# A change to a kernel

A Trainium2 kernel in raw Bass. Each change is traced through the code before it is run; then its result is given, and at the end why.

## The inputs

From the reference program:

~~~python
kernel_name = 'mk_gnn_preln_d4_gnn_r32_dc3f7c'
~~~

The reference program's inputs, by name, type and shape:

~~~text
x: float32 [50000, 96]
src: int32 [50000]
dst: int32 [50000]
edge_attr_32: float32 [50000, 32]
edge_attr_96: float32 [50000, 96]
edge_weight: float32 [50000]
L0_gnn_Wq: float32 [96, 96]
L0_gnn_bq: float32 [96]
L0_gnn_Wk: float32 [96, 96]
L0_gnn_bk: float32 [96]
L0_gnn_We: float32 [96, 96]
L0_gnn_be: float32 [96]
L0_gnn_Wv: float32 [96, 96]
L0_gnn_bv: float32 [96]
L1_gnn_mW1: float32 [128, 96]
L1_gnn_mb1: float32 [96]
L1_gnn_mW2: float32 [96, 96]
L1_gnn_mb2: float32 [96]
L1_gnn_gW1: float32 [128, 96]
L1_gnn_gb1: float32 [96]
L1_gnn_gW2: float32 [96, 1]
L1_gnn_gb2: float32 [1]
L1_gnn_uW1: float32 [192, 96]
L1_gnn_ub1: float32 [96]
L1_gnn_uW2: float32 [96, 96]
L1_gnn_ub2: float32 [96]
L1_gnn_ln_g: float32 [96]
L1_gnn_ln_b: float32 [96]
L3_gnn_W: float32 [96, 96]
L3_gnn_b: float32 [96]
~~~

## The kernel

This version passes the check below. Parts that the changes do not touch are left out, as marked.

~~~python
from contextlib import ExitStack
import concourse.bass as bass
from concourse import mybir
P = 128
N = 50000
D = 96
HEADS = 8
HD = D // HEADS
ED = 32
CH = -(-N // (P * 8)) * 8
J = 8
NB = CH // J
# ... lines 13 to 16 left out
OF = [len(range(h, NB, K)) for h in range(K)]
GB = K
ROWS = P * CH
# ... lines 20 to 22 left out
CHS = CH + J
SLOTS = P * CHS
# ... lines 25 to 30 left out
FAR = 1048576.0
WZ = D + HEADS
# ... lines 33 to 38 stand in the diff
ALU = mybir.AluOpType
ACT = mybir.ActivationFunctionType
# ... lines 41 to 45 left out
        self.first, self.base, self.n = 0, 0, 0
    def loop(self):
        self.first, self.n = self.n, 0
    def step(self, index):
        self.base, self.n = index * self.per_step + self.first, 0
    def add(self, ins):
        ins.then_inc(self.sem, 1)
        self.n += 1
    def settle(self):
        self.eng.wait_ge(self.sem, self.base + self.n)
    def do(self, ins):
        self.add(ins)
        self.settle()
# ... lines 59 to 62 left out
        self.pair, self.base = pair, [0] * K
# ... lines 64 to 67 left out
    def close(self, of, passes=1):
# ... lines 69 to 81 left out
    first = 1 - (-max(lags)) // K
# ... lines 83 to 109 left out
def program(nc, x, src, dst, edge_attr_32, edge_attr_96, edge_weight,
            Wq, bq, Wk, bk, We, be, Wv, bv,
            mW1, mb1, mW2, mb2, gW1, gb1, gW2, gb2, uW1, ub1, uW2, ub2, ln_g, ln_b, W3, b3, out):
    V, A, T, G = nc.vector, nc.scalar, nc.tensor, nc.gpsimd
    outer = ExitStack()
    def dram(name, rows, width):
        return nc.dram_tensor(name, [rows, width], F32, kind="Internal").ap()
    kv_t = dram("kv_t", ROWS, KW)
    hd_t = dram("hd_t", ROWS, D)
    e_t = dram("e_t", ROWS, D)
    xd_t = dram("xd_t", ROWS, D)
    hT_t = dram("hT_t", D, NB * TURN)
    h1_t = dram("h1_t", ROWS + SLOTS, D)
    u0_t = dram("u0_t", SLOTS, D)
    agg0_t = dram("agg0_t", ROWS, WZ)
    agg1_t = dram("agg1_t", ROWS, D)
    x1s_t = dram("x1s_t", SLOTS, D)
# ... lines 127 to 133 stand in the diff
    e96_tail = dram("e96_tail", CH, D)
    e32_tail = dram("e32_tail", CH, ED)
    out_tail = dram("out_tail", CH, D)
    with outer:
        def sb(name, shape, dt=F32, ctx=outer):
            return ctx.enter_context(nc.sbuf_tensor(name, shape, dt))
        def ps(name, shape, ctx):
            return ctx.enter_context(nc.psum_tensor(name, shape, F32))
        s_stream = [Stream([nc.alloc_semaphore(name=f"gathered{k}_{h}") for h in range(K)]) for k in range(3)]
# ... lines 143 to 159 left out
        def cols(t, b):
            return t[:, bass.ds(b * J, J)]
        def rows_of(table, first, b):
            return table[first:first + ROWS, :].rearrange("(p j) d -> p j d", p=P)[:, bass.ds(b * J, J), :]
        def slots_of(table, first, b):
            return table[first:first + SLOTS, :].rearrange("(p j) d -> p j d", p=P)[:, bass.ds(b * J, J), :]
# ... lines 166 to 184 left out
        B = sb("B", [P, P])
        src_i = sb("src_i", [P, CH], I32)
        scan = sb("scan", [P, CH, 3])
        out_e = sb("out_e", [P, CHS], I32)
        row_e = sb("row_e", [P, CH], I32)
        kc_e = sb("kc_e", [P, CHS, 5])
# ... lines 191 to 197 stand in the diff
        idx_s = sb("idx_s", [P, K, J], I32)
        F = sb("F", [P, WZ])
# ... lines 200 to 234 left out
        seg = sb("seg", [P, CH, WP], F32, nodes)
# ... lines 236 to 259 left out
        def ln_norm(act, b, xin, to, rn, s_rn, func, w=J):
# ... lines 261 to 264 left out
        def gather_rows(act, n, h, index, b, s_ix, s_free):
            s_free.wait(act, h, 16 * J * n)
            A.copy(idx_s[:, h, :], cols(index, b)).then_inc(s_ix, 1)
        def gathers(table, to, h, done):
            G.sem_inc(s_turn_p)
            for j in range(J):
                G.indirect_dma_start(out=to(j), out_offset=None, in_=table,
                                     in_offset=bass.IndirectOffsetOnAxis(ap=idx_s[:, h, j:j + 1], axis=0)
                                     ).then_inc(done, 16)
# ... lines 274 to 287 left out
        with ExitStack() as ph:
# ... lines 289 to 298 left out
            row_f = sb("row_f", [P, CH], F32, ph)
# ... lines 300 to 451 left out
        with ExitStack() as p0:
# ... lines 453 to 462 left out
            s_x, s_g, s_st, s_sh, s_sx = (quad("n0_x_in"), s_stream[0], quad("n0_stored"), quad("n0_h_stored"),
                                          quad("n0_own_stored"))
            s_ix, s_mv, s_sd, s_rn, s_h, s_tp, s_tc, s_kf, s_kd, s_one = map(sem, (
# ... lines 466 to 469 left out
            with nc.Block() as block:
# ... lines 471 to 534 left out
                def _(act):
# ... lines 536 to 543 left out
                    def norm(b, n, h):
# ... lines 545 to 552 left out
                        last.then_inc(s_h, 1)
                    def turned(b, n, h):
                        after(act, s_kf, 4 * b - 12)
                        act.wait_ge(s_st[h], 32 * n)
                        for g in range(2):
                            after(act, s_tp, 2 * b + g + 1)
                            A.copy(hT[0:D, h, g, :], tp[h % 2][g][0:D, :]).then_inc(s_tc, 1)
# ... lines 560 to 562 left out
                def _(dve):
# ... lines 564 to 566 left out
                    def stats(b, n, h):
                        dve.wait_ge(s_x[h], 48 * (n + 1))
                        s_g.wait(dve, h, 16 * J * (n + 1))
# ... lines 570 to 584 left out
                    def copy(b, n, h):
                        dve.wait_ge(s_st[h], 32 * n)
                        for i in range(4):
                            after(dve, s_kf, 4 * b + i + 1)
                            V.tensor_copy(kv[:, h, 2 * i:2 * i + 2, WP:KW], kb[i][:]).then_inc(s_kd, 1)
# ... lines 590 to 592 left out
        with ExitStack() as p0:
# ... lines 594 to 602 left out
            yx = sb("d1_yx", [P, K, J, 2 * D], F32, p0)
# ... lines 604 to 613 left out
            s_ea, s_ht, s_h0, s_x, s_se, s_st, s_sc = (
# ... lines 615 to 624 left out
            with nc.Block() as block:
                @block.sync
                def _(sp):
# ... lines 628 to 637 left out
                    def load_h0(b, n, h):
# ... lines 639 to 641 left out
                        sp.dma_start(h0[:, h], rows_of(h1_t, 0, b)).then_inc(s_h0[h], 16)
# ... lines 643 to 645 left out
                    def store_e(b, n, h):
# ... lines 647 to 649 left out
                        sp.dma_start(rows_of(e_t, 0, b), ee[:, h]).then_inc(s_se[h], 16)
                    def store(b, n, h):
# ... lines 652 to 664 stand in the diff
                    def step(b, n, h):
                        after(pool, s_sl, 2 * b + 2)
                        pool.sem_inc(s_turn_p)
                        for j in range(J):
                            G.indirect_dma_start(
                                out=kv_t.rearrange("r (a w) -> (r a) w", w=WP),
                                out_offset=bass.IndirectOffsetOnAxis(ap=idx_s[:, h, j:j + 1], axis=0),
# ... lines 672 to 674 left out
                    for h in range(K):
                        s_sc.wait(pool, h, 16 * J * OF[h])
# ... lines 677 to 715 left out
                def _(act):
                    def slots(b, n, h):
                        s_sc.wait(act, h, 16 * J * n)
                        A.copy(idx_s[:, h, :], cols(seg_i, b)).then_inc(s_sl, 1)
                        A.copy(seg_s[:, h], cols(seg, b)).then_inc(s_sl, 1)
                    def turned(g):
                        def run(b, n, h):
                            after(act, s_eo[g], b - 1)
                            after(act, s_te[g], b + 1)
                            A.copy(eaT[0:D, h % 2, g, :], te[g][0:D, :]).then_inc(s_tc[g], 1)
# ... lines 726 to 732 left out
                        return run
                    def norm(b, n, h):
# ... lines 735 to 741 stand in the diff
                           (4, lambda b, n, h: ln_root(act, b, mv2[:, h], rn2[:, h], s_mv2, s_sd2)),
                           (3, norm), (0, gelu(0)), (-3, slots), (4, norm2), (-1, gelu(1)),
                           (2, lambda b, n, h: ln_root(act, b, mv[:, h], rn[:, h], s_mv, s_sd)), (0, turned(1)))
                @block.vector
                def _(dve):
# ... lines 747 to 756 left out
                    def add(g):
                        def run(b, n, h):
                            c = slice(4 * g, 4 * g + 4)
                            after(dve, s_ln, b - 3)
                            dve.wait_ge(s_h0[h], 16 * (n + 1))
                            after(dve, s_po[g], b + 1)
                            V.tensor_tensor(hs[:, h, c, :], h0[:, h, c, :], po[g][:], ALU.add).then_inc(s_hs[g], 1)
                        return run
# ... lines 765 to 774 left out
                    def update(b, n, h):
                        own3.step(b)
                        after(dve, s_ln, b + 1)
                        own3.do(V.tensor_tensor(ln[:, h], ln[:, h], r_all[:, 0:1, :].to_broadcast([P, J, D]), ALU.mult))
# ... lines 779 to 785 stand in the diff
                        after(dve, s_rn2, b - 3)
                        after(dve, s_mv2, b)
                        ln_stats(dve, own4, b, yx[:, h, :, D:2 * D], st[:, 1], mv2[:, h], s_mv2)
# ... lines 789 to 794 left out
        s_sc.close(OF)
        hand_over()
        with ExitStack() as p1:
# ... lines 798 to 802 left out
            g_ = sb("e0_g", [P, K, J, WZ], F32, p1)
# ... lines 804 to 823 left out
            s_hd, s_e, s_x, s_g, s_ss, s_sh = (
# ... lines 825 to 829 left out
            s_ix, s_ms, s_pe, s_ke, s_rs, s_sc, s_ex, s_rd, s_s, s_rz, s_ho, s_x1, s_xb, s_mv, s_sd, s_rn, s_h = map(sem, (
# ... lines 831 to 838 left out
            with nc.Block() as block:
                @block.sync
                def _(sp):
                    def load_hd(b, n, h):
# ... lines 843 to 845 left out
                        sp.dma_start(hd[:, h % 2], rows_of(hd_t, 0, b)).then_inc(s_hd[h], 16)
                    def load_e(b, n, h):
                        after(sp, s_rs, b - 3)
                        sp.sem_inc(s_turn_s)
                        sp.dma_start(ee[:, h], rows_of(e_t, 0, b)).then_inc(s_e[h], 16)
                    def load_x(b, n, h):
# ... lines 852 to 855 left out
                        sp.dma_start(xs[:, h], rows_of(xd_t, 0, b)).then_inc(s_x[h], 16)
                    def store_sums(b, n, h):
                        after(sp, s_s, b + 1)
                        sp.sem_inc(s_turn_s)
                        sp.dma_start(rows_of(agg0_t, 0, b), S[:, h]).then_inc(s_ss[h], 16)
                    def store_xb(b, n, h):
                        after(sp, s_xb, b + 1)
                        sp.sem_inc(s_turn_s)
                        sp.dma_start(slots_of(x1s_t, 0, b), xb[:, h % 2]).then_inc(s_sb[h % 2], 16)
                    def store_h(b, n, h):
                        after(sp, s_h, b + 1)
                        sp.sem_inc(s_turn_s)
                        sp.dma_start(slots_of(h1_t, ROWS, b), hh[:, h]).then_inc(s_sh[h], 16)
                    def store_u(b, n, h):
# ... lines 870 to 873 left out
                        sp.dma_start(slots_of(u0_t, 0, b), us[:, h % 2]).then_inc(s_su[h % 2], 16)
# ... lines 875 to 883 left out
                def _(pool):
# ... lines 885 to 890 left out
                    for h in range(K):
                        pool.wait_ge(s_ss[h], 16 * OF[h])
# ... lines 893 to 987 left out
                def _(dve):
# ... lines 989 to 998 left out
                    def keys(b, n, h):
                        s_g.wait(dve, h, 16 * J * (n + 1))
# ... lines 1001 to 1020 left out
                    def messages(b, n, h):
                        after(dve, s_s, b - 3)
                        after(dve, s_ex, b + 1)
                        V.tensor_tensor(heads(g_[:, h, :, 0:D]), heads(gk[:, h, :, WP + D:KW]),
                                        per_head(g_[:, h, :, D:WZ]), ALU.mult).then_inc(s_rd, 1)
# ... lines 1026 to 1049 left out
                    def add(b, n, h):
                        dve.wait_ge(s_x[h], 16 * (n + 1))
                        after(dve, s_h, b - 3)
                        after(dve, s_xb, b - 3)
                        V.tensor_tensor(x1[:, h], ho[:], xs[:, h], ALU.add).then_inc(s_x1, 1)
# ... lines 1055 to 1094 left out
        with ExitStack() as p3:
            xe = sb("e1_x", [P, K, J, ED + D], F32, p3)
            xT = sb("e1_xT", [P, 2, 2, 4 * P], F32, p3)
            mT = sb("e1_mT", [D + 1, 2, 2, 4 * P], F32, p3)
            gT = sb("e1_gT", [D + 1, 2, 2, 4 * P], F32, p3)
            gate = sb("e1_gate", [P, K, J, 1], F32, p3)
            g_ = sb("e1_g", [P, K, J, D], F32, p3)
            S = sb("e1_S", [P, K, J, D], F32, p3)
            u0 = sb("e1_u0", [P, K, J, D], F32, p3)
            ur = sb("e1_ur", [P, K, J, D], F32, p3)
            uT = sb("e1_uT", [D + 1, 2, 2, 4 * P], F32, p3)
            h1 = sb("e1_h1", [P, K, J, D], F32, p3)
            xb = sb("e1_xb", [P, K, J, D], F32, p3)
            hs = sb("e1_h", [P, K, J, D], F32, p3)
            ln = sb("e1_ln", [P, K, J, D], F32, p3)
            x2 = sb("e1_x2", [P, K, J, D], F32, p3)
            y0 = sb("e1_y0", [P, K, J, D], F32, p3)
            st = sb("e1_st", [P, 2, J, 6], F32, p3)
            mv = sb("e1_mv", [P, K, J, 2], F32, p3)
            rn = sb("e1_rn", [P, K, 3, J], F32, p3)
            mv2 = sb("e1_mv2", [P, K, J, 2], F32, p3)
            rn2 = sb("e1_rn2", [P, K, 3, J], F32, p3)
            tp = ps("e1_tp", [P, 4 * P], p3)
            pm = ps("e1_pm", [P, 4 * P], p3)
            pg = ps("e1_pg", [P, 4 * P], p3)
            po = [ps(f"e1_po{g}", [P, 4, D + 1], p3) for g in range(2)]
            pu = ps("e1_pu", [P, 4 * P], p3)
            pv = [ps(f"e1_pv{g}", [P, 4, D], p3) for g in range(2)]
            s_e, s_g, s_ss, s_u, s_h1, s_xb, s_st = (
# ... lines 1124 to 1127 left out
            s_ix, s_ms, s_s, s_tp, s_tc, s_pm, s_pg, s_mt, s_gt = map(sem, (
# ... lines 1129 to 1136 left out
            with nc.Block() as block:
                @block.sync
                def _(sp):
# ... lines 1140 to 1142 left out
                    def load_u(b, n, h):
                        after(sp, s_pr, b - 3)
                        sp.sem_inc(s_turn_s)
                        sp.dma_start(u0[:, h], slots_of(u0_t, 0, b)).then_inc(s_u[h], 16)
                    def load_h1(b, n, h):
# ... lines 1148 to 1150 left out
                        sp.dma_start(h1[:, h], slots_of(h1_t, ROWS, b)).then_inc(s_h1[h], 16)
                    def load_xb(b, n, h):
                        after(sp, s_x2, b - 3)
                        sp.sem_inc(s_turn_s)
                        sp.dma_start(xb[:, h], slots_of(x1s_t, 0, b)).then_inc(s_xb[h], 16)
                    def store_sums(b, n, h):
                        after(sp, s_s, b + 1)
                        sp.sem_inc(s_turn_s)
                        sp.dma_start(rows_of(agg1_t, 0, b), S[:, h]).then_inc(s_ss[h], 16)
                    def store(b, n, h):
                        after(sp, s_y0, b + 1)
# ... lines 1162 to 1168 stand in the diff
                    for h in range(K):
                        sp.wait_ge(s_st[h], 32 * OFX[h])
                @block.gpsimd
                def _(pool):
                    def step(b, n, h):
                        after(pool, s_ix, b + 1)
                        after(pool, s_tp, 2 * b - 6)
                        gathers(h1_t, lambda j: xe[:, h, j, ED:ED + D], h, s_g[h])
                    def first_rows():
                        for h in range(K):
                            pool.wait_ge(s_ss[h], 16 * OF[h])
                        G.indirect_dma_start(out=Z[:, 0:D], out_offset=None, in_=agg1_t,
                                             in_offset=bass.IndirectOffsetOnAxis(ap=idx_f[:], axis=0)
                                             ).then_inc(s_single, 16)
                    def hidden(b, n, h):
# ... lines 1184 to 1187 left out
                        G.tensor_tensor(ur[:, h, 0:w], S[:, h, 0:w], u0[:, h, 0:w], ALU.add).then_inc(s_pr, 1)
# ... lines 1189 to 1192 left out
                def _(pe):
                    pe.wait_ge(s_one, 3)
                    def turn(g):
                        def run(b, n, h):
                            if g == 0:
                                pe.wait_ge(s_e[h], 48 * (n + 1))
                                s_g.wait(pe, h, 16 * J * (n + 1))
# ... lines 1200 to 1251 left out
                def _(act):
                    def slots(b, n, h):
                        gather_rows(act, n, h, row_e, b, s_ix, s_g)
                    def masks(b, n, h):
                        after(act, s_s, b - 3)
                        A.copy(scan_s[:, h], cols(scan, b)).then_inc(s_ms, 1)
                    def turned(g):
                        def run(b, n, h):
# ... lines 1260 to 1262 left out
                            A.copy(xT[:, h % 2, g, :], tp[:]).then_inc(s_tc, 1)
# ... lines 1264 to 1297 left out
                    def norm2(b, n, h):
                        act.wait_ge(s_st[h], 32 * n)
                        after(act, s_rn2, b + 1)
                        for j in range(tiles(b, HALF)):
                            last = A.activation(y0[:, h, j, :], x2[:, h, j, :], ACT.Relu,
# ... lines 1303 to 1309 left out
                def _(dve):
                    own, own2, own3, own4, own5, own6, first = (
                        Own(dve, s_own, J - 1), Own(dve, s_own2, 1), Own(dve, s_own3, 1),
                        Own(dve, s_own4, 1), Own(dve, s_own5, 1), Own(dve, s_own6, 3), Own(dve, s_v))
                    V.memset(mT[D:D + 1], 1.0).then_inc(s_one, 1)
# ... lines 1315 to 1320 stand in the diff
                            after(dve, s_s, b - 3)
                            after(dve, s_th[g], b + 1)
                            V.scalar_tensor_tensor(out=g_[:, h, c, :], in0=gate[:, h, c, :].to_broadcast([P, 4, D]),
# ... lines 1324 to 1350 left out
                    def add(g):
                        def run(b, n, h):
                            w = tiles(b, 4)
                            c = slice(4 * g, 4 * g + w)
                            after(dve, s_ln, b - 3)
                            dve.wait_ge(s_h1[h], 16 * (n + 1))
                            after(dve, s_pv[g], b + 1)
                            V.tensor_tensor(hs[:, h, c, :], h1[:, h, c, :], pv[g][:, 0:w, :], ALU.add
                                            ).then_inc(s_hs[g], 1)
                        return half(g, run)
# ... lines 1361 to 1371 left out
                    def update(b, n, h):
# ... lines 1373 to 1379 left out
                        dve.wait_ge(s_st[h], 32 * n)
# ... lines 1381 to 1386 left out
                    def scale2(b, n, h):
                        own6.step(b)
                        after(dve, s_mv2, b + 1)
                        dve.wait_ge(s_st[h], 32 * n)
# ... lines 1391 to 1417 left out
        def first_slots(table, first):
            return table[first:first + SLOTS, :].rearrange("(p j) d -> p j d", p=P)[:, CH, :]
# ... lines 1420 to 1426 left out
        with ExitStack() as p5:
            g_ = sb("r0_g", [P, K, J, D], F32, p5)
            yo = sb("r0_yo", [P, K, J, D], F32, p5)
# ... lines 1430 to 1432 left out
            ys = sb("r0_y", [P, K, J, D], F32, p5)
            yn = sb("d3_y", [P, K, J, D], F32, p5)
# ... lines 1435 to 1448 left out
            s_g, s_yo, s_cx, s_st, s_xn, s_sz, s_so = (
                s_stream[0], quad("r0_own_in"), quad("r0_start_stored"), quad("r0_stored"), quad("d3_in"),
                quad("d3_z_stored"), quad("d3_out_stored"))
            s_ix, s_ms, s_ck, s_cy, s_cu, s_ss, s_up, s_y, s_own, s_v, s_cr, s_zv, s_zo = map(sem, (
                "r0_rows_set", "r0_masks_set", "r0_start_term", "r0_start_sum", "r0_start_added", "r0_sums", "r0_summed", "r0_values", "r0_vector",
                "r0_vector_first", "r0_carry", "r0_first_values", "r0_first_stored"))
            s_x3, s_xo, s_mv, s_sd, s_rn, s_h, s_tp, s_tc, s_pz, s_z, s_o, s_own1, s_own2 = map(sem, (
# ... lines 1456 to 1459 left out
            with nc.Block() as block:
                @block.sync
                def _(sp):
                    def load(b, n, h):
# ... lines 1464 to 1474 stand in the diff
                        sp.dma_start(slots_of(c_t, 0, b), cs[:, h]).then_inc(s_cx[h], 16)
# ... lines 1476 to 1482 stand in the diff
                        sp.dma_start(rows_of(z_t, 0, b), zt[:, h]).then_inc(s_sz[h], 16)
                    def store_out(b, n, h):
                        after(sp, s_o, b + 1)
                        sp.sem_inc(s_turn_s)
                        c = bass.ds(b * J, J)
                        sp.dma_start(out_v[0:SPLIT, c, :], ot[0:SPLIT, h]).then_inc(s_so[h], 16)
# ... lines 1489 to 1500 stand in the diff
                        sp.wait_ge(s_st[h], 16 * OF[h])
                        sp.wait_ge(s_sz[h], 16 * OF[h])
                        sp.wait_ge(s_so[h], 48 * OF[h])
                    sp.dma_start(out[FULL * CH:N, :], out_tail[0:TAIL, :]).then_inc(s_t, 16)
                    sp.wait_ge(s_t, 16)
                @block.gpsimd
                def _(pool):
# ... lines 1508 to 1514 stand in the diff
                    def start(b, n, h):
                        after(pe, s_cy, b + 1)
# ... lines 1517 to 1521 left out
                    def add(b, n, h):
                        after(pe, s_ss, b + 1)
                        for g in range(2):
                            last = T.matmul(pu[h % 2][g][:], ident[:], S[:, h % 2, 4 * g:4 * g + 4, :], start=False, stop=True)
                        last.then_inc(s_up, 1)
# ... lines 1527 to 1541 left out
                    skewed(pe, (-1, product), (-2, turn), (1, start), (1, add))
                    pe.wait_ge(s_y, NB - 1)
                    T.matmul(pc[:], B[:], S[:, (NB - 1) % 2, J - 1, :], start=True, stop=True).then_inc(s_cr, 1)
# ... lines 1545 to 1551 stand in the diff
                        act.wait_ge(s_yo[h], 16 * (n + 1))
                        act.wait_ge(s_cx[h], 16 * n)
                        after(act, s_cy, b - 3)
                        for j in range(J):
                            last = A.activation(cs[:, h, j, :], yo[:, h, j, :], ACT.Copy, scale=cols(kc_e, b)[:, j, 1:2])
                        last.then_inc(s_ck, 1)
                    def value(b, n, h):
                        act.wait_ge(s_st[h], 16 * n)
                        after(act, s_up, b + 1)
                        for j in range(J):
                            last = A.activation(ys[:, h, j, :], pu[h % 2][j // 4][:, j % 4, :], ACT.Copy,
                                                scale=cols(kc_e, b)[:, j, 0:1])
                        last.then_inc(s_y, 1)
                    def norm(b, n, h):
                        after(act, s_tp, 2 * b - 2)
                        ln_norm(act, b, x3[:, h], h3[:, h % 2], rn[:, h], s_rn, ACT.Relu).then_inc(s_h, 1)
                    def turned(b, n, h):
                        after(act, s_pz, 2 * b - 2)
                        for g in range(2):
                            after(act, s_tp, 2 * b + 1 + g)
                            A.copy(hT[:, h % 2, g, :], tp[g][0:D, :]).then_inc(s_tc, 1)
                    def copy(b, n, h):
                        act.wait_ge(s_sz[h], 16 * n)
                        after(act, s_o, b - 3)
                        for g in range(2):
                            after(act, s_pz, 2 * b + 1 + g)
                            A.copy(zt[:, h, 4 * g:4 * g + 4, :], po[g][:]).then_inc(s_z, 1)
# ... lines 1579 to 1584 left out
                def _(dve):
# ... lines 1586 to 1589 left out
                    def sums(b, n, h):
# ... lines 1591 to 1593 left out
                        s_g.wait(dve, h, 16 * J * (n + 1))
                        scan_step(dve, own, h, D, g_[:, h], S, 2, s_ss, b + 1)
                        own.end()
                    def add(b, n, h):
                        dve.wait_ge(s_xn[h], 32 * (n + 1))
                        after(dve, s_h, b - 3)
                        after(dve, s_xo, b - 3)
                        V.tensor_tensor(x3[:, h], xn[:, h], yn[:, h], ALU.add).then_inc(s_x3, 1)
                        after(dve, s_x3, b + 1)
                        after(dve, s_rn, b - 3)
                        ln_stats(dve, own1, b, x3[:, h], st, mv[:, h], s_mv)
# ... lines 1605 to 1612 left out
                    def start_sum(b, n, h):
                        after(dve, s_ck, b + 1)
                        after(dve, s_cu, b - 1)
                        V.tensor_tensor(cy[:, h % 2], cs[:, h], yo[:, h], ALU.add).then_inc(s_cy, 1)
# ... lines 1617 to 1626 left out
        with ExitStack() as p6:
            H = sb("H", [P, CH, D], F32, p6)
            g_ = sb("r_g", [P, GB, J, D], F32, p6)
# ... lines 1630 to 1634 left out
            s_v, s_ix, s_g, s_up, s_s, s_st, s_ss = (sem("r_vector"), sem("r_rows_set"), s_stream[2],
                                                     sem("r_summed"), sem("r_values"), sem("r_stored"), sem("r_sums"))
            s_c, s_h = quad("r_start_loaded"), quad("r_values_loaded")
# ... lines 1638 to 1641 left out
            s_cr, s_z, s_zo, s_fv = (sem("r_carry"), sem("r_first_values"), sem("r_first_stored"),
# ... lines 1643 to 1666 left out
                own.settle()
            with nc.Block() as block:
# ... lines 1669 to 1678 stand in the diff
                        def store(b, n, h):
# ... lines 1680 to 1700 stand in the diff
                    sp.wait_ge(s_zo, 16 * MID)
                @block.gpsimd
                def _(pool):
                    def one(r, odd):
                        after(pool, s_st, 16 * (NB + 1) * r)
                        after(pool, s_zo, 16 * r)
                        pool.sem_inc(s_turn_p)
                        def step(b, n, h):
# ... lines 1709 to 1720 stand in the diff
                    rounds(pool, one)
                @block.tensor
                def _(pe):
                    def one(r, odd):
                        def start(b, n, h):
                            if isinstance(r, int) and r == 0:
                                pe.wait_ge(s_h[h], 16 * (n + 1))
                            pe.wait_ge(s_c[h], 16 * (r * OF[h] + n + 1))
# ... lines 1729 to 1732 left out
                            for to, c in parts:
                                T.matmul(to, ident[:], cols(H, b)[:, c, :], start=True, stop=False)
                                T.matmul(to, ident[:], cs[:, h, c, :], start=False, stop=False)
                        def add(b, n, h):
                            if is_last(b):
                                after(pe, s_v, r * per_round + b * per_batch + 8)
                                T.matmul(pu[h % 2][0][:], ident[:], S[:, h % 2, 0:4, :], start=False, stop=True
                                         ).then_inc(s_pu, 1)
                                after(pe, s_v, r * per_round + b * per_batch + 14)
                                T.matmul(pu[h % 2][1][:, 0:3, :], ident[:], S[:, h % 2, 4:7, :], start=False, stop=True
                                         ).then_inc(s_pu, 1)
                                after(pe, s_ss, r * NB + b + 1)
                                T.matmul(pc[:], B[:], S[:, h % 2, J - 1, :], start=True, stop=True).then_inc(s_cr, 1)
                                T.matmul(p_end[:], ident[:], S[:, h % 2, J - 1, :], start=False, stop=True
                                         ).then_inc(s_up, 1)
                                return
                            after(pe, s_ss, r * NB + b + 1)
                            for g in range(2):
                                last = T.matmul(pu[h % 2][g][:], ident[:], S[:, h % 2, 4 * g:4 * g + 4, :],
                                                start=False, stop=True)
                            last.then_inc(s_up, 1)
# ... lines 1754 to 1756 left out
                @block.scalar
                def _(act):
# ... lines 1759 to 1765 stand in the diff
                            if not is_last(b):
                                after(act, s_up, r * NB + b + 1)
                            v, k = cols(H, b), cols(kc_e, b)
# ... lines 1769 to 1783 left out
                def _(dve):
                    own, first = Own(dve, s_v), Own(dve, s_fv)
                    first.do(V.memset(S[:], 0.0))
                    def one(r, odd):
                        def step(b, n, h):
# ... lines 1789 to 1792 left out
                            s_g.wait(dve, h, gathered(r, n + 1, h, 16 * len(ends)))
# ... lines 1794 to 1810 left out
        with ExitStack() as p7:
            g_ = sb("l_g", [P, K, J, D], F32, p7)
            yo = sb("l_yo", [P, K, J, D], F32, p7)
# ... lines 1814 to 1829 left out
            s_g = s_stream[0]
            s_ld, s_x2, s_sx, s_sz = quad("l_loaded"), quad("l_x2_in"), quad("l_x3_stored"), quad("l_z_stored")
            s_ix, s_ms, s_ss, s_up, s_xv, s_v, s_fv, s_cr, s_zv = map(sem, (
                "l_rows_set", "l_masks_set", "l_sums", "l_summed", "l_values", "l_vector", "l_vector_first",
                "l_carry", "l_first_values"))
            s_x3, s_mv, s_sd, s_rn, s_h, s_tp, s_tc, s_pz, s_z, s_own1, s_own2 = map(sem, (
                "l_x3", "l_stats", "l_root", "l_scale", "l_h_ready", "l_tp_full", "l_tp_copied", "l_po_full",
                "l_z_ready", "l_vector_stats", "l_vector_scale"))
            with nc.Block() as block:
                @block.sync
# ... lines 1840 to 1846 stand in the diff
                        sp.dma_start(x2[:, h], slots_of(x2s_t, 0, b)).then_inc(s_x2[h], 16)
                    def store_x3(b, n, h):
                        after(sp, s_x3, b + 1)
                        sp.dma_start(slots_of(x3s_t, 0, b), x3[:, h]).then_inc(s_sx[h], 16)
                    def store_z(b, n, h):
                        after(sp, s_z, b + 1)
                        sp.dma_start(slots_of(z_t, ROWS, b), zt[:, h]).then_inc(s_sz[h], 16)
# ... lines 1854 to 1858 left out
                @block.gpsimd
                def _(pool):
# ... lines 1861 to 1867 stand in the diff
                    def start(b, n, h):
                        pe.wait_ge(s_ld[h], 32 * (n + 1))
                        after(pe, s_xv, b - 1)
                        for g in range(2):
                            c = slice(4 * g, 4 * g + 4)
                            T.matmul(pu[h % 2][g][:], ident[:], yo[:, h, c, :], start=True, stop=False)
                            T.matmul(pu[h % 2][g][:], ident[:], cs[:, h, c, :], start=False, stop=False)
                    def add(b, n, h):
                        after(pe, s_ss, b + 1)
                        for g in range(2):
                            last = T.matmul(pu[h % 2][g][:], ident[:], S[:, h % 2, 4 * g:4 * g + 4, :],
                                            start=False, stop=True)
                        last.then_inc(s_up, 1)
                        if isinstance(b, int) and b == NB - 1:
                            pe.wait_ge(s_xv, NB - 1)
                            T.matmul(pc, B[:], S[:, h % 2, J - 1, :], start=True, stop=True).then_inc(s_cr, 1)
# ... lines 1884 to 1898 left out
                    skewed(pe, (1, edges_only(add)), (0, edges_only(start)), (5, product), (4, turn), total=NX)
                @block.scalar
# ... lines 1901 to 1907 stand in the diff
                        after(act, s_up, b + 1)
                        after(act, s_x3, b - 1)
                        for j in range(J):
                            last = A.activation(xv[:, h % 2, j, :], pu[h % 2][j // 4][:, j % 4, :], ACT.Copy,
                                                scale=cols(kc_e, b)[:, j, 4:5])
                        last.then_inc(s_xv, 1)
                    def norm(b, n, h):
                        after(act, s_tp, 2 * b - 2)
                        ln_norm(act, b, x3[:, h], h3[:, h % 2], rn[:, h], s_rn, ACT.Relu, tiles(b, J)).then_inc(s_h, 1)
                    def turned(b, n, h):
                        after(act, s_pz, 2 * b - 2)
                        for g in range(tiles(b, 2)):
                            after(act, s_tp, 2 * b + 1 + g)
                            c = slice(0, P * tiles(b, 4))
                            A.copy(hT[:, h % 2, g, c], tp[g][0:D, c]).then_inc(s_tc, 1)
# ... lines 1923 to 1933 left out
                def _(dve):
# ... lines 1935 to 1939 left out
                    def sums(b, n, h):
# ... lines 1941 to 1943 left out
                        s_g.wait(dve, h, 16 * J * (n + 1))
                        scan_step(dve, own, h, D, g_[:, h], S, 2, s_ss, b + 1)
                        own.end()
                    def add(b, n, h):
                        dve.wait_ge(s_sx[h], 16 * n)
                        after(dve, s_h, b - 3)
                        if isinstance(b, int) and b == NB:
                            finish_round(dve, first, s_cr, 1, zs[:], s_zv, pc)
                            dve.wait_ge(s_zv, 1)
                            V.scalar_tensor_tensor(out=x3[:, h, 0, :], in0=zs[:], scalar=rz[:], in1=zx[:, D:2 * D],
                                                   op0=ALU.mult, op1=ALU.add).then_inc(s_x3, 1)
                        else:
                            after(dve, s_xv, b + 1)
                            dve.wait_ge(s_x2[h], 16 * (n + 1))
                            V.tensor_tensor(x3[:, h], xv[:, h % 2], x2[:, h], ALU.add).then_inc(s_x3, 1)
                        after(dve, s_x3, b + 1)
                        after(dve, s_rn, b - 3)
                        ln_stats(dve, own1, b, x3[:, h], st[:, h], mv[:, h], s_mv, tiles(b, J))
# ... lines 1962 to 1968 left out
        with ExitStack() as p8:
            dst_s = sb("e3_out_s", [P, K, J], I32, p8)
            g_ = sb("e3_g", [P, K, J, D], F32, p8)
# ... lines 1972 to 1976 left out
            s_g, s_d, s_ld = s_stream[0], s_stream[1], quad("e3_loaded")
            s_ix, s_io, s_ms, s_o, s_own, s_v, s_cr = map(sem, (
                "e3_rows_set", "e3_out_rows_set", "e3_masks_set", "e3_out_ready", "e3_vector", "e3_vector_first",
                "e3_carry"))
            with nc.Block() as block:
                @block.sync
                def _(sp):
                    def load(b, n, h):
                        after(sp, s_o, b - 3)
                        sp.dma_start(zo[:, h], slots_of(z_t, ROWS, b)).then_inc(s_ld[h], 16)
                        sp.dma_start(x3[:, h], slots_of(x3s_t, 0, b)).then_inc(s_ld[h], 16)
                    skewed(sp, (0, load), total=NX)
                @block.gpsimd
                def _(pool):
# ... lines 1991 to 2005 left out
                    for h in range(K):
                        s_d.wait(pool, h, 16 * J * OF[h] + (16 if h == NB % K else 0))
# ... lines 2008 to 2012 left out
                def _(act):
                    def slots(b, n, h):
                        s_g.wait(act, h, 16 * J * n)
                        A.copy(idx_s[:, h, :], cols(row_e, b)).then_inc(s_ix, 1)
# ... lines 2017 to 2076 left out
~~~

## The check

Each version is built for the chip and then run in the instruction-level simulator with its race detector on. The run must end, and the outputs must be finite and agree with the reference within bounds. A version can fail by a data race, a semaphore race, a deadlock, NaN or inf, wrong values, a read of memory that it has not written, or a refusal by the build. The simulator fills memory that was never written with NaN and refuses most reads of bytes that still belong to an earlier tile.

## Change 1, to the kernel above

~~~diff
--- before.py
+++ after.py
@@ -33,6 +33,9 @@
 WP = 2
 KW = 2 * D + WP
 TURN = 8 * P
+Y_STATIC = SLOTS
+Y_SLOTS = [SLOTS + ROWS, 0]
+Y_ROWS = [ROWS + 2 * SLOTS, SLOTS + ROWS]
 assert NB % 2 == 1 and 0 < TAIL < CH
 F32 = mybir.dt.float32
 I32 = mybir.dt.int32
@@ -127,7 +130,7 @@
     x2n_t = dram("x2n_t", ROWS, D)
     x2s_t = dram("x2s_t", SLOTS, D)
     x3s_t = dram("x3s_t", SLOTS, D)
-    y_t = [dram(f"y{k}_t", ROWS + SLOTS, D) for k in range(2)]
+    y_t = dram("y_t", ROWS + 2 * SLOTS, D)
     c_t = dram("c_t", SLOTS, D)
     z_t = dram("z_t", ROWS + SLOTS, D)
     x_tail = dram("x_tail", CH, D)
@@ -191,7 +194,8 @@
         zx = sb("zx", [P, YW])
         z0 = sb("z0", [P, D])
         zs = sb("zs", [P, D])
-        ptr_e = sb("ptr_e", [P, CH])
+        ptr_e = sb("ptr_e", [P, CH], I32)
+        row_y = [ptr_e, src_i]
         eps = sb("eps", [P, 1])
         zeros = sb("zeros", [P, WZ])
         scan_s = sb("scan_s", [P, K, J, 3])
@@ -652,13 +656,12 @@
                         after(sp, s_y0, b + 1)
                         sp.sem_inc(s_turn_s)
                         sp.dma_start(rows_of(x2n_t, 0, b), yx[:, h, :, D:2 * D]).then_inc(s_st[h], 16)
-                        for t in y_t:
-                            sp.dma_start(rows_of(t, 0, b), yx[:, h, :, 0:D]).then_inc(s_st[h], 16)
+                        sp.dma_start(rows_of(y_t, Y_STATIC, b), yx[:, h, :, 0:D]).then_inc(s_st[h], 16)
                     skewed(sp, (6, store_e), (2, load_x), (-2, load), (7, store), (0, load_h0), (-2, load_turned))
                     clear_stale(sp)
                     for h in range(K):
                         sp.wait_ge(s_se[h], 16 * OF[h])
-                        sp.wait_ge(s_st[h], 48 * OF[h])
+                        sp.wait_ge(s_st[h], 32 * OF[h])
                 @block.gpsimd
                 def _(pool):
                     bound = pool.to_reg(ROWS * (KW // WP) - 1)
@@ -735,7 +738,7 @@
                         after(act, s_x2, b - 3)
                         ln_norm(act, b, hs[:, h], ln[:, h], rn[:, h], s_rn, ACT.Identity).then_inc(s_ln, 1)
                     def norm2(b, n, h):
-                        act.wait_ge(s_st[h], 48 * n)
+                        act.wait_ge(s_st[h], 32 * n)
                         ln_norm(act, b, yx[:, h, :, D:2 * D], yx[:, h, :, 0:D], rn2[:, h], s_rn2, ACT.Relu
                                 ).then_inc(s_y0, 1)
                     skewed(act, (0, turned(0)),
@@ -779,7 +782,7 @@
                         own3.do(V.tensor_tensor(ln[:, h], ln[:, h], r_all[:, 1:2, :].to_broadcast([P, J, D]), ALU.add))
                         own3.end()
                         dve.wait_ge(s_x[h], 48 * (n + 1))
-                        dve.wait_ge(s_st[h], 48 * n)
+                        dve.wait_ge(s_st[h], 32 * n)
                         V.tensor_tensor(yx[:, h, :, D:2 * D], xs[:, h], ln[:, h], ALU.add).then_inc(s_x2, 1)
                     def stats2(b, n, h):
                         after(dve, s_x2, b + 1)
@@ -1162,7 +1165,7 @@
                         after(sp, s_yn, b + 1)
                         sp.sem_inc(s_turn_s)
                         sp.dma_start(slots_of(x2s_t, 0, b), x2[:, h]).then_inc(s_st[h], 16)
-                        sp.dma_start(slots_of(y_t[1], ROWS, b), y0[:, h]).then_inc(s_st[h], 16)
+                        sp.dma_start(slots_of(y_t, Y_SLOTS[1], b), y0[:, h]).then_inc(s_st[h], 16)
                     skewed(sp, (7, edges_only(store_sums)), (3, edges_only(load)), (7, load_xb), (6, load_u),
                            (13, store), (6, load_h1), total=NX)
                     clear_stale(sp)
@@ -1315,6 +1318,15 @@
                     V.memset(gT[D:D + 1], 1.0).then_inc(s_one, 1)
                     V.memset(uT[D:D + 1], 1.0).then_inc(s_one, 1)
                     first.do(V.memset(S[:, K - 1, J - 1, :], 0.0))
+                    row_f, at_y = seg[:, :, 0], seg[:, :, 1]
+                    first.do(V.tensor_copy(row_f, row_e[:]))
+                    first.add(V.tensor_scalar(at_y, row_f, float(SLOTS), None, ALU.add))
+                    first.do(V.tensor_scalar(row_f, row_f, float(ROWS), None, ALU.is_lt))
+                    first.add(V.tensor_copy(row_y[0][:], at_y))
+                    first.do(V.tensor_scalar(row_f, row_f, float(SLOTS + ROWS), float(-SLOTS - ROWS), ALU.mult,
+                                             ALU.add))
+                    first.do(V.tensor_tensor(at_y, at_y, row_f, ALU.add))
+                    first.do(V.tensor_copy(row_y[1][:], at_y))
                     def gated(g):
                         def run(b, n, h):
                             c = slice(4 * g, 4 * g + 4)
@@ -1464,11 +1476,11 @@
                         after(sp, s_x3, b - 3)
                         sp.sem_inc(s_turn_s)
                         sp.dma_start(xn[:, h], rows_of(x2n_t, 0, b)).then_inc(s_xn[h], 16)
-                        sp.dma_start(yn[:, h], rows_of(y_t[0], 0, b)).then_inc(s_xn[h], 16)
+                        sp.dma_start(yn[:, h], rows_of(y_t, Y_STATIC, b)).then_inc(s_xn[h], 16)
                     def load_own(b, n, h):
                         after(sp, s_cy, b - 3)
                         sp.sem_inc(s_turn_s)
-                        sp.dma_start(yo[:, h], slots_of(y_t[1], ROWS, b)).then_inc(s_yo[h], 16)
+                        sp.dma_start(yo[:, h], slots_of(y_t, Y_SLOTS[1], b)).then_inc(s_yo[h], 16)
                     def store_c(b, n, h):
                         after(sp, s_ck, b + 1)
                         sp.sem_inc(s_turn_s)
@@ -1476,7 +1488,7 @@
                     def store_y(b, n, h):
                         after(sp, s_y, b + 1)
                         sp.sem_inc(s_turn_s)
-                        sp.dma_start(slots_of(y_t[0], ROWS, b), ys[:, h]).then_inc(s_st[h], 16)
+                        sp.dma_start(slots_of(y_t, Y_SLOTS[0], b), ys[:, h]).then_inc(s_st[h], 16)
                     def store_z(b, n, h):
                         after(sp, s_z, 2 * b + 2)
                         sp.sem_inc(s_turn_s)
@@ -1489,12 +1501,12 @@
                         sp.dma_start(out_v[SPLIT:FULL, c, :], ot[SPLIT:FULL, h]).then_inc(s_so[h], 16)
                         sp.dma_start(out_tail.rearrange("(a j) d -> a j d", a=1)[:, c, :], ot[FULL:P, h]
                                      ).then_inc(s_so[h], 16)
-                    sp.dma_start(y_t[0][ROWS:ROWS + SLOTS, :].rearrange("(p j) d -> p j d", p=P)[:, CH + 1:CHS, :],
+                    sp.dma_start(y_t[Y_SLOTS[0]:Y_SLOTS[0] + SLOTS, :].rearrange("(p j) d -> p j d", p=P)[:, CH + 1:CHS, :],
                                  zeros[:, 0:D].unsqueeze(1).to_broadcast([P, J - 1, D])).then_inc(s_zo, 16)
                     skewed(sp, (-6, load), (-2, load_own), (1, store_z), (1, store_c), (2, store_out), (3, store_y))
                     clear_stale(sp)
                     sp.wait_ge(s_zv, 1)
-                    sp.dma_start(first_slots(y_t[0], ROWS), zs[:]).then_inc(s_zo, 16)
+                    sp.dma_start(first_slots(y_t, Y_SLOTS[0]), zs[:]).then_inc(s_zo, 16)
                     sp.wait_ge(s_zo, 32)
                     for h in range(K):
                         sp.wait_ge(s_cx[h], 16 * OF[h])
@@ -1508,7 +1520,7 @@
                     def step(b, n, h):
                         after(pool, s_ix, b + 1)
                         after(pool, s_ss, b - 3)
-                        gathers(y_t[1], lambda j: g_[:, h, j, :], h, s_g[h])
+                        gathers(y_t[0:Y_ROWS[1], :], lambda j: g_[:, h, j, :], h, s_g[h])
                     skewed(pool, (0, step))
                 @block.tensor
                 def _(pe):
@@ -1545,7 +1557,7 @@
                 @block.scalar
                 def _(act):
                     def slots(b, n, h):
-                        gather_rows(act, n, h, row_e, b, s_ix, s_g)
+                        gather_rows(act, n, h, row_y[1], b, s_ix, s_g)
                         after(act, s_ss, b - 3)
                         A.copy(scan_s[:, h], cols(scan, b)).then_inc(s_ms, 1)
                     def begin(b, n, h):
@@ -1669,10 +1681,10 @@
                 @block.sync
                 def _(sp):
                     def one(r, odd):
-                        to = y_t[1 - odd]
+                        to = Y_SLOTS[1 - odd]
                         def load(b, n, h):
                             if isinstance(r, int) and r == 0:
-                                sp.dma_start(cols(H, b), slots_of(y_t[0], ROWS, b)).then_inc(s_h[h], 16)
+                                sp.dma_start(cols(H, b), slots_of(y_t, Y_SLOTS[0], b)).then_inc(s_h[h], 16)
                             after(sp, s_up, r * NB + b - 3)
                             sp.sem_inc(s_turn_s)
                             sp.dma_start(cs[:, h], slots_of(c_t, 0, b)).then_inc(s_c[h], 16)
@@ -1680,21 +1692,21 @@
                             if is_last(b):
                                 after(sp, s_pv, r + 1)
                                 sp.sem_inc(s_turn_s)
-                                sp.dma_start(slots_of(to, ROWS, b)[:, 0:J - 1, :], cols(H, b)[:, 0:J - 1, :]
+                                sp.dma_start(slots_of(y_t, to, b)[:, 0:J - 1, :], cols(H, b)[:, 0:J - 1, :]
                                              ).then_inc(s_st, 16)
                                 after(sp, s_s, r * NB + b + 1)
                                 sp.sem_inc(s_turn_s)
-                                sp.dma_start(slots_of(to, ROWS, b)[:, J - 1, :], cols(H, b)[:, J - 1, :]
+                                sp.dma_start(slots_of(y_t, to, b)[:, J - 1, :], cols(H, b)[:, J - 1, :]
                                              ).then_inc(s_st, 16)
                                 return
                             after(sp, s_s, r * NB + b + 1)
                             sp.sem_inc(s_turn_s)
-                            sp.dma_start(slots_of(to, ROWS, b), cols(H, b)).then_inc(s_st, 16)
+                            sp.dma_start(slots_of(y_t, to, b), cols(H, b)).then_inc(s_st, 16)
                         after(sp, s_up, r * NB)
                         sp.sem_inc(s_turn_s)
                         skewed(sp, (1, store), (-3, load))
                         after(sp, s_z, r + 1)
-                        sp.dma_start(first_slots(to, ROWS), zs[:]).then_inc(s_zo, 16)
+                        sp.dma_start(first_slots(y_t, to), zs[:]).then_inc(s_zo, 16)
                     rounds(sp, one)
                     clear_stale(sp)
                     sp.wait_ge(s_st, 16 * MID * (NB + 1))
@@ -1709,12 +1721,12 @@
                             after(pool, s_ix, 2 * (r * NB + b) + 2)
                             after(pool, s_ss, r * NB + b + 1 - GB)
                             if not is_last(b):
-                                gathers(y_t[odd], lambda j: g_[:, h % GB, j, :], h, s_g[h])
+                                gathers(y_t[0:Y_ROWS[odd], :], lambda j: g_[:, h % GB, j, :], h, s_g[h])
                                 return
                             G.sem_inc(s_turn_p)
                             for j in range(J):
                                 done = s_g[h] if j < J - 2 else s_end[j - J + 2]
-                                G.indirect_dma_start(out=g_[:, h % GB, j, :], out_offset=None, in_=y_t[odd],
+                                G.indirect_dma_start(out=g_[:, h % GB, j, :], out_offset=None, in_=y_t[0:Y_ROWS[odd], :],
                                                      in_offset=bass.IndirectOffsetOnAxis(ap=idx_s[:, h, j:j + 1], axis=0)
                                                      ).then_inc(done, 16)
                         skewed(pool, (0, step))
@@ -1759,7 +1771,7 @@
                     def one(r, odd):
                         def slots(b, n, h):
                             s_g.wait(act, h, gathered(r, n, h))
-                            A.copy(idx_s[:, h, :], cols(row_e, b)).then_inc(s_ix, 1)
+                            A.copy(idx_s[:, h, :], cols(row_y[odd], b)).then_inc(s_ix, 1)
                             after(act, s_ss, r * NB + b - 3)
                             A.copy(scan_s[:, h], cols(scan, b)).then_inc(s_ix, 1)
                         def value(b, n, h):
@@ -1840,7 +1852,7 @@
                 def _(sp):
                     def load(b, n, h):
                         after(sp, s_up, b - 3)
-                        sp.dma_start(yo[:, h], slots_of(y_t[0], ROWS, b)).then_inc(s_ld[h], 16)
+                        sp.dma_start(yo[:, h], slots_of(y_t, Y_SLOTS[0], b)).then_inc(s_ld[h], 16)
                         sp.dma_start(cs[:, h], slots_of(c_t, 0, b)).then_inc(s_ld[h], 16)
                     def load_x2(b, n, h):
                         after(sp, s_x3, b - 3)
@@ -1861,7 +1873,7 @@
                     def step(b, n, h):
                         after(pool, s_ix, b + 1)
                         after(pool, s_ss, b - 3)
-                        gathers(y_t[0], lambda j: g_[:, h, j, :], h, s_g[h])
+                        gathers(y_t[0:Y_ROWS[0], :], lambda j: g_[:, h, j, :], h, s_g[h])
                     skewed(pool, (0, step))
                 @block.tensor
                 def _(pe):
@@ -1901,7 +1913,7 @@
                 def _(act):
                     def slots(b, n, h):
                         s_g.wait(act, h, 16 * J * n)
-                        A.copy(idx_s[:, h, :], cols(row_e, b)).then_inc(s_ix, 1)
+                        A.copy(idx_s[:, h, :], cols(row_y[0], b)).then_inc(s_ix, 1)
                         after(act, s_ss, b - 3)
                         A.copy(scan_s[:, h], cols(scan, b)).then_inc(s_ms, 1)
                     def value(b, n, h):
~~~

### Trace

1. Hunks in order.
- Constants `Y_STATIC = SLOTS`, `Y_SLOTS`, `Y_ROWS`.
- The two DRAM tables `y_t[0]`, `y_t[1]` become one `y_t` of ROWS + 2*SLOTS rows.
- `ptr_e` becomes I32; `row_y = [ptr_e, src_i]`.
- d1: one static store instead of two; `s_st` counts go 48 → 32 in the sync tail, `norm2` and `update`.
- e1: the store of `y0` goes to `Y_SLOTS[1]`; seven new DVE instructions build `row_y`, with `seg` as scratch and `first` (`s_v`) counting.
- r0: loads, stores, zero fill, first slots, gather source and index table.
- Rounds (p6): `to` is a row offset; load, stores, gathers and index copy change.
- l: load of `yo`, gather source and index copy.

2. Numbers. 50000/1024 rounds up to 49, so CH = 392, NB = 49, ROWS = 50176, CHS = 400, SLOTS = 51200. `b - 3` together with the indices 0..K-1 gives K = 4. `y_t` has 152576 rows: [0, 51200) is slots 1, [51200, 101376) is static, [101376, 152576) is slots 0. `Y_SLOTS = [101376, 0]` and `Y_ROWS = [152576, 101376]`. `slots_of(y_t, 101376, b)` ends at 152576, exactly the end. No access leaves the table.

3. Index arithmetic. The old index is r < 50176 for static and 50176 + s for slot s. The DVE forms `at_y = r + 51200`. For r = 10 that is 51210, static row 10. For slot 0 it is 101376, the first row of slots 0. Copying it to `row_y[0]` is right. The mask is r < 50176, then mask*101376 - 101376: 0 for static and -101376 for a slot. Static keeps 51210; slot 0 becomes 0 and slot 51199 becomes 51199. `row_y[1]` is right. All values lie below 2^24, where the Trainium skill's VectorE page calls integers exact.

4. Order inside the seven instructions. `first.do(tensor_copy(row_f, row_e))` settles before `at_y` reads. `first.add(at_y = row_f + SLOTS)` is not settled before `first.do(row_f = row_f < ROWS)` overwrites `row_f`. Could the overwrite reach elements not yet read? The second instruction follows on the same in-order VectorE stream, reads the same elements in the same pattern, and writes each only after its own read of it. The skill's hazard note concerns a read after a write; this is a write after a read, on which it says nothing either way. The settle then waits for base + n, which counts both. `first.add(copy row_y[0] <- at_y)` comes next, and `first.do(row_f * ...)` settles on a count that includes it, so `at_y = at_y + row_f` overwrites only after that copy. The last copy follows a settle. The order likely holds.

5. Operands. `seg` is [P, CH, 2] F32, so `seg[:, :, 0]` and `seg[:, :, 1]` are strided [P, 392] views, legal in SBUF. `row_e` is I32 and converted on read. Inputs start at partition 0, and the `row_y` outputs are I32 in SBUF. `Own` counts relatively, so the added increments move only its own waits. Whether another engine waits on this `s_v` by an absolute number is in left-out lines. `s_one` still gets its three memsets against `pe.wait_ge(s_one, 3)`.

6. Is `seg` alive in p3? It is allocated on `nodes`. d1 reads it through `A.copy(seg_s[:, h], cols(seg, b))`, ordered before p3 by the blocks. No printed line closes `nodes` before p3. p6 needs H at 392*96*4 = 150528 bytes, so some close may occur, but its place is left out. Nothing printed contradicts use in p3.

7. `ptr_e` and `src_i`. Both have 392 four-byte words per partition, so the size is unchanged. Earlier users of `ptr_e` as F32 are left out; engine operations would convert integer-valued data either way. The printed readers of indices in p3 and later use `row_e`, `out_e` or `row_y`. ACT reads `row_e` in p3 while the DVE also reads it, which is read against read. The `row_y` writes end inside the e1 block, and p5, p6 and p7 read them in later blocks.

8. d1 counts. `store` now issues x2n and one y: 32 per batch. `norm2` and `update` wait 32*n, and the tail waits 32*OF[h], with OF[0] = 13 giving 416. At b = 4 (h = 0, n = 1) the wait is 32, which batch 0's store meets. For b = 0 the wait is 0. In e1, x2s and y are still two stores, matching `32 * n` and `32 * OFX[h]`.

9. Who writes each region before reading. Static is written in d1 and read in r0 by `load` and the gathers. Slots 1 is written in e1 by `slots_of(y_t, Y_SLOTS[1], b)`, with columns past 392 by the NX batches as before. Slots 0 is written in r0 by `store_y`, by the zero fill of columns 393..399 and by `first_slots` at column 392. The r0 gathers take `y_t[0:101376]`, which excludes slots 0, so r0's stores and gathers are disjoint even by declared range.

10. Rounds. With `odd = 1`, the gather declares [0, 101376) and the stores go to 101376 and up: disjoint. With `odd = 0`, the gather declares `y_t[0:152576, :]` while the stores of the same round go to `to = Y_SLOTS[1] = 0`, rows [0, 51200). The store of batch 0 waits `s_s` 1, while the gather of batch 5 waits only its own slot and `s_ix`. Neither orders the other. Do they share bytes? By step 3 every index in `row_y[0]` is at least 51200, so the rows fetched are in [51200, 152576), never in the stored range. A detector following fetched addresses sees no conflict; one charging the whole declared source would call this a data race. The printed scatters into `kv_t` issue eight DMAs with the whole table as `out` and no wait between them, which leans to actual addresses, though one queue issues them all. The Trainium skill does not say.

11. Round to round. Round r+1 gathers wait `s_st` at 16*(NB+1)*r and `s_zo`, unchanged. `store` starts after `s_up` r*NB, so the previous round's gathers of the now overwritten slots have been consumed. In p6, `load` of H reads slots 0 in round 0; the first stores into slots 0 come in the next round. Index table and gather source match in each place: r0 uses `row_y[1]`, rounds `row_y[odd]`, l `row_y[0]`. l reads slots 0 as before.

12. Weighing. Index arithmetic, counts, bounds and first writes all close. The riskiest new access is the `odd = 0` gather declared over rows that the same round stores; `at_y = row_f + SLOTS` closes it by keeping every fetched row at or above 51200. What stays open is a detector that charges the declared range, and the lifetime of `seg`. The forecast is a pass by a narrow margin, with a data race as the next possibility.

Verdict before the run: it passes the check (chance of passing: 56 in 100).

### Result

The version passed the check.

## Why change 1 passed

A near version was refused by the build:

~~~text
AssertionError: ran out of SBUF while allocating tensor e1_y0 (dt.float32[128, 4, 8, 96]); need 12288B, have 11488B (base=217856, top=229344)
  line 2086, in kernel: program(nc, *args)
  line 1113, in program: y0 = sb("e1_y0", [P, K, J, D], F32, p3)
  line 141, in sb: return ctx.enter_context(nc.sbuf_tensor(name, shape, dt))
~~~

From that version to this one (the hunks that bear on the fault; 4 others are left out):

~~~diff
--- before.py
+++ after.py
@@ -190,10 +191,10 @@
         out_e = sb("out_e", [P, CHS], I32)
         row_e = sb("row_e", [P, CH], I32)
-        row_y = [sb(f"row_y{k}", [P, CH], I32) for k in range(2)]
         kc_e = sb("kc_e", [P, CHS, 5])
         zx = sb("zx", [P, YW])
         z0 = sb("z0", [P, D])
         zs = sb("zs", [P, D])
-        ptr_e = sb("ptr_e", [P, CH])
+        ptr_e = sb("ptr_e", [P, CH], I32)
+        row_y = [ptr_e, src_i]
         eps = sb("eps", [P, 1])
         zeros = sb("zeros", [P, WZ])
@@ -1113,6 +1114,4 @@
             y0 = sb("e1_y0", [P, K, J, D], F32, p3)
             st = sb("e1_st", [P, 2, J, 6], F32, p3)
-            row_f = sb("e1_row_f", [P, CH], F32, p3)
-            at_y = sb("e1_at_y", [P, CH], F32, p3)
             mv = sb("e1_mv", [P, K, J, 2], F32, p3)
             rn = sb("e1_rn", [P, K, 3, J], F32, p3)
@@ -1320,12 +1319,13 @@
                     V.memset(uT[D:D + 1], 1.0).then_inc(s_one, 1)
                     first.do(V.memset(S[:, K - 1, J - 1, :], 0.0))
-                    first.do(V.tensor_copy(row_f[:], row_e[:]))
-                    first.add(V.tensor_scalar(at_y[:], row_f[:], float(SLOTS), None, ALU.add))
-                    first.do(V.tensor_scalar(row_f[:], row_f[:], float(ROWS), None, ALU.is_lt))
-                    first.add(V.tensor_copy(row_y[1][:], at_y[:]))
-                    first.do(V.tensor_scalar(row_f[:], row_f[:], float(SLOTS + ROWS), float(-SLOTS - ROWS), ALU.mult,
+                    row_f, at_y = seg[:, :, 0], seg[:, :, 1]
+                    first.do(V.tensor_copy(row_f, row_e[:]))
+                    first.add(V.tensor_scalar(at_y, row_f, float(SLOTS), None, ALU.add))
+                    first.do(V.tensor_scalar(row_f, row_f, float(ROWS), None, ALU.is_lt))
+                    first.add(V.tensor_copy(row_y[0][:], at_y))
+                    first.do(V.tensor_scalar(row_f, row_f, float(SLOTS + ROWS), float(-SLOTS - ROWS), ALU.mult,
                                              ALU.add))
-                    first.do(V.tensor_tensor(at_y[:], at_y[:], row_f[:], ALU.add))
-                    first.do(V.tensor_copy(row_y[0][:], at_y[:]))
+                    first.do(V.tensor_tensor(at_y, at_y, row_f, ALU.add))
+                    first.do(V.tensor_copy(row_y[1][:], at_y))
                     def gated(g):
                         def run(b, n, h):
~~~

The near version ran out of SBUF in the e1 phase. An index table of [P, CH] takes 392 * 4 = 1568 B per partition. The near version added two permanent ones, `sb(f"row_y{k}", [P, CH], I32)`, and two more in p3, `e1_row_f` and `e1_at_y`. Its message gives base 217856 and top 229344: 11488 B left for `e1_y0`, which needs 12288 B, so it is 800 B short.

`row_y = [ptr_e, src_i]` removes 3136 B, so `e1_y0` fits with 2336 B to spare. The later `st`, `mv`, `rn`, `mv2` and `rn2` take 384 + 256 + 384 + 256 + 384 = 1664 B and leave 672 B. The two scratch tensors, another 3136 B, still could not fit, so `row_f, at_y = seg[:, :, 0], seg[:, :, 1]` is needed as well. The rule is the allocator's limit, from the message; the sums come from printed shapes.

Reuse is sound only if `ptr_e`, `src_i` and `seg` hold nothing needed later. Their last readers are partly left out; the pass supports it. In rounds with `odd` 0 the source declares all 152576 rows while stores go to rows below 51200. `row_y[0]` holds only indices of 51200 or more, so no fetched byte is being stored.

On a chip. No chip run of this version is shown, and a pass in the simulator leaves that open.

The trace in hindsight. The forecast was right. Steps 3 and 10 decided it by index values. Space was touched only in step 6, for `H` in p6, and in step 7, "so the size is unchanged"; that holds, but e1's small margin went unseen.

Step 7 is false in "use `row_e`, `out_e` or `row_y`": after its allocation `out_e` is printed nowhere, and `first_rows` indexes with `idx_f`. Step 11 is false in "Round r+1 gathers wait `s_st` at 16*(NB+1)*r": that is round r's wait; round r+1 waits 16 * 50 * (r+1), which is 800 for round 1.

Steps 5, 6 and 7 rested on left-out lines about `s_v`, the life of `seg` and earlier users of `ptr_e`. The result settles for the simulator that these fail no check, and that the overlapping declared range raises no race.

To carry over. When a change adds index tables or scratch beside a nearly full phase, add up the bytes through the last allocation of that phase; where dead tensors are reused instead, check their last readers, and check that gathered index values stay out of the rows stored at the same time.
